# Layer-0 shift's path through the layer-1 context projection: moved from the projection matmuls to the residual rows, with the GpSimd order and mask-job slots adjusted

A Trainium2 kernel in raw Bass, reviewed for correctness before it was run.

## The reference

~~~python
import numpy as np
import jax
import jax.numpy as jnp
def _softmax(x, axis=-1):
    return jax.nn.softmax(x, axis=axis)
def _gelu(x):
    return jax.nn.gelu(x, approximate=True)
def _silu(x):
    return jax.nn.silu(x)
def _sigmoid(x):
    return jax.nn.sigmoid(x)
def _layernorm(x, axis=-1, eps=1e-05):
    m = jnp.mean(x, axis=axis, keepdims=True)
    v = jnp.var(x, axis=axis, keepdims=True)
    return (x - m) / jnp.sqrt(v + eps)
def _scatter_add(tgt, idx, src, axis=0):
    return tgt.at[idx].add(src)
def _segment_sum(src, seg, n):
    return jax.ops.segment_sum(src, seg, n)
kernel_name = 'mk_adj_seq_d2_adj_r2_1f9991'
def setup_inputs(seed: int=0):
    np.random.seed(seed)
    _w = jnp.asarray
    def _rec_inputs():
        import jax
        import jax.numpy as jnp
        _gk = jax.random.key(seed)
        x = 7.22e-05 + 1 * jax.random.normal(jax.random.fold_in(_gk, 1), (16, 512, 256), jnp.float32)
        _a = jax.random.bernoulli(jax.random.fold_in(_gk, 2), 0.0078125, (16, 512, 512))
        _a = jnp.logical_or(_a, jnp.swapaxes(_a, -1, -2))
        _a = jnp.logical_or(_a, jnp.eye(512, dtype=bool))
        adj = _a.astype(jnp.int32)
        return (x, adj)
    x, adj = _rec_inputs()
    def _L0_gnn_setup():
        import jax, jax.numpy as jnp
        import numpy as np
        B, N, E, FF, L = (8, 1024, 256, 128, 2)
        LN_EPS = 1e-05
        SCALE = float(np.sqrt(FF))
        def layer_norm(x, g, b):
            m = jnp.mean(x, axis=-1, keepdims=True)
            v = jnp.mean(jnp.square(x - m), axis=-1, keepdims=True)
            return (x - m) * jax.lax.rsqrt(v + LN_EPS) * g + b
        key = jax.random.key(seed)
        ks = jax.random.split(key, 9)
        s = 0.02
        node_fts = jax.random.normal(ks[0], (B, N, E), jnp.float32)
        rel_edges = jax.random.randint(ks[1], (B, N, N), 0, 2, jnp.int32)
        Wq = jax.random.normal(ks[2], (L, FF, E), jnp.float32) * s
        bq = jnp.zeros((L, FF), jnp.float32)
        Wk = jax.random.normal(ks[3], (L, FF, E), jnp.float32) * s
        bk = jnp.zeros((L, FF), jnp.float32)
        Wc = jax.random.normal(ks[4], (L, E, E), jnp.float32) * s
        ln_g = jnp.ones((L, E), jnp.float32)
        ln_b = jnp.zeros((L, E), jnp.float32)
        return {'node_fts': node_fts, 'rel_edges': rel_edges, 'Wq': Wq, 'bq': bq, 'Wk': Wk, 'bk': bk, 'Wc': Wc, 'ln_g': ln_g, 'ln_b': ln_b}
    _L0_gnn_all = _L0_gnn_setup()
    _L0_gnn_in = {k: v for k, v in _L0_gnn_all.items() if k in ('Wq', 'bq', 'Wk', 'bk', 'Wc', 'ln_g', 'ln_b')}
    del _L0_gnn_all
    def _L1_gnn_setup():
        import jax, jax.numpy as jnp
        import numpy as np
        B, N, D, H = (4, 1024, 256, 8)
        HD = D // H
        EPS = 1e-05
        key = jax.random.key(seed)
        ks = jax.random.split(key, 12)
        x = jax.random.normal(ks[0], (B, N, D), dtype=jnp.float32)
        adj = jax.random.randint(ks[1], (B, N, N), 0, 2, dtype=jnp.int32)
        adj = jnp.maximum(adj, jnp.eye(N, dtype=jnp.int32)[None, :, :])
        s = 1.0 / np.sqrt(D)
        Wq = jax.random.uniform(ks[2], (D, D), jnp.float32, -s, s)
        bq = jnp.zeros((D,), jnp.float32)
        Wk = jax.random.uniform(ks[3], (D, D), jnp.float32, -s, s)
        bk = jnp.zeros((D,), jnp.float32)
        Wv = jax.random.uniform(ks[4], (D, D), jnp.float32, -s, s)
        bv = jnp.zeros((D,), jnp.float32)
        Wo = jax.random.uniform(ks[5], (D, D), jnp.float32, -s, s)
        bo = jnp.zeros((D,), jnp.float32)
        gamma = jnp.ones((D,), jnp.float32)
        beta = jnp.zeros((D,), jnp.float32)
        return {'x': x, 'adj': adj, 'Wq': Wq, 'bq': bq, 'Wk': Wk, 'bk': bk, 'Wv': Wv, 'bv': bv, 'Wo': Wo, 'bo': bo, 'gamma': gamma, 'beta': beta}
    _L1_gnn_all = _L1_gnn_setup()
    _L1_gnn_in = {k: v for k, v in _L1_gnn_all.items() if k in ('Wq', 'bq', 'Wk', 'bk', 'Wv', 'bv', 'Wo', 'bo', 'gamma', 'beta')}
    del _L1_gnn_all
    return {'x': x, 'adj': adj, 'L0_gnn_Wq': _L0_gnn_in['Wq'], 'L0_gnn_bq': _L0_gnn_in['bq'], 'L0_gnn_Wk': _L0_gnn_in['Wk'], 'L0_gnn_bk': _L0_gnn_in['bk'], 'L0_gnn_Wc': _L0_gnn_in['Wc'], 'L0_gnn_ln_g': _L0_gnn_in['ln_g'], 'L0_gnn_ln_b': _L0_gnn_in['ln_b'], 'L1_gnn_Wq': _L1_gnn_in['Wq'], 'L1_gnn_bq': _L1_gnn_in['bq'], 'L1_gnn_Wk': _L1_gnn_in['Wk'], 'L1_gnn_bk': _L1_gnn_in['bk'], 'L1_gnn_Wv': _L1_gnn_in['Wv'], 'L1_gnn_bv': _L1_gnn_in['bv'], 'L1_gnn_Wo': _L1_gnn_in['Wo'], 'L1_gnn_bo': _L1_gnn_in['bo'], 'L1_gnn_gamma': _L1_gnn_in['gamma'], 'L1_gnn_beta': _L1_gnn_in['beta']}
def reference(x, adj, L0_gnn_Wq, L0_gnn_bq, L0_gnn_Wk, L0_gnn_bk, L0_gnn_Wc, L0_gnn_ln_g, L0_gnn_ln_b, L1_gnn_Wq, L1_gnn_bq, L1_gnn_Wk, L1_gnn_bk, L1_gnn_Wv, L1_gnn_bv, L1_gnn_Wo, L1_gnn_bo, L1_gnn_gamma, L1_gnn_beta):
    import jax
    import jax.numpy as jnp
    def _L0_gnn_ref(node_fts, rel_edges, Wq, bq, Wk, bk, Wc, ln_g, ln_b):
        import jax, jax.numpy as jnp
        import numpy as np
        B, N, E, FF, L = (8, 1024, 256, 128, 2)
        LN_EPS = 1e-05
        SCALE = float(np.sqrt(FF))
        def layer_norm(x, g, b):
            m = jnp.mean(x, axis=-1, keepdims=True)
            v = jnp.mean(jnp.square(x - m), axis=-1, keepdims=True)
            return (x - m) * jax.lax.rsqrt(v + LN_EPS) * g + b
        x = node_fts
        mask = rel_edges == 0
        for k in range(L):
            q = jnp.einsum('bnd,fd->bnf', x, Wq[k]) + bq[k]
            kk = jnp.einsum('bnd,fd->bnf', x, Wk[k]) + bk[k]
            scores = jnp.einsum('bof,bif->boi', q, kk) / SCALE
            scores = jnp.where(mask, -10000000000.0, scores)
            attn = jax.nn.softmax(scores, axis=2)
            attn = jnp.where(mask, 0.0, attn)
            ctx = jnp.einsum('boi,bid->bod', attn, x)
            ctx = jnp.einsum('bnd,ed->bne', ctx, Wc[k])
            x = layer_norm(x + ctx, ln_g[k], ln_b[k])
        return x
    def _L1_gnn_ref(x, adj, Wq, bq, Wk, bk, Wv, bv, Wo, bo, gamma, beta):
        import jax, jax.numpy as jnp
        import numpy as np
        B, N, D, H = (4, 1024, 256, 8)
        HD = D // H
        EPS = 1e-05
        b, n, d = x.shape
        scale = 1.0 / np.sqrt(HD).astype(np.float32)
        q = (x @ Wq + bq).reshape(b, n, H, HD)
        k = (x @ Wk + bk).reshape(b, n, H, HD)
        v = (x @ Wv + bv).reshape(b, n, H, HD)
        scores = jnp.einsum('bnhd,bmhd->bhnm', q, k) * scale
        mask = (adj == 0)[:, None, :, :]
        scores = jnp.where(mask, jnp.float32(-jnp.inf), scores)
        attn = jax.nn.softmax(scores, axis=-1)
        h = jnp.einsum('bhnm,bmhd->bnhd', attn, v).reshape(b, n, d)
        h = h @ Wo + bo
        y = h + x
        mu = jnp.mean(y, axis=-1, keepdims=True)
        var = jnp.mean(jnp.square(y - mu), axis=-1, keepdims=True)
        return (y - mu) * jax.lax.rsqrt(var + EPS) * gamma + beta
    x = _L0_gnn_ref(x, adj, L0_gnn_Wq, L0_gnn_bq, L0_gnn_Wk, L0_gnn_bk, L0_gnn_Wc, L0_gnn_ln_g, L0_gnn_ln_b)
    x = _L1_gnn_ref(x, adj, L1_gnn_Wq, L1_gnn_bq, L1_gnn_Wk, L1_gnn_bk, L1_gnn_Wv, L1_gnn_bv, L1_gnn_Wo, L1_gnn_bo, L1_gnn_gamma, L1_gnn_beta)
    return x
_drawn_inputs = setup_inputs
def setup_inputs(seed=0):
    import zlib
    import numpy as np
    out = dict(_drawn_inputs(seed))
    spreads = {'L0_gnn_bq': (0.0, 0.8),
     'L0_gnn_bk': (0.0, 0.8),
     'L0_gnn_ln_g': (1.0, 0.2),
     'L0_gnn_ln_b': (0.0, 0.1),
     'L1_gnn_bq': (0.0, 0.8),
     'L1_gnn_bk': (0.0, 0.8),
     'L1_gnn_bv': (0.0, 0.1),
     'L1_gnn_bo': (0.0, 0.1),
     'L1_gnn_gamma': (1.0, 0.2),
     'L1_gnn_beta': (0.0, 0.1)}
    factors = {'L0_gnn_Wq': 3.66, 'L0_gnn_Wk': 3.491}
    for name, (base, spread) in spreads.items():
        noise = np.random.default_rng([zlib.crc32(name.encode()), seed]).standard_normal(out[name].shape)
        drawn = base * np.exp(spread * noise) if base else spread * noise
        out[name] = jnp.asarray(drawn.astype(out[name].dtype))
    for name, factor in factors.items():
        out[name] = (out[name] * factor).astype(out[name].dtype)
    return out
~~~

## The kernel before

This version passed the check below.

Parts that the change does not touch are left out, as marked.

~~~python
from contextlib import ExitStack
import concourse.bass as bass
from concourse import mybir
P = 128
NB, N, D = 16, 512, 256
F = 128
H, HD = 8, 32
NT = N // P
DC = D // P
LN_EPS = 1e-5
L0_SCALE = float(F) ** -0.5 / 256
L1_SCALE = float(HD) ** -0.5 / 256
MASKED = -1e33
UP = 16.0
NONE_LEFT = 1e28
SUM_FLOOR = 0.5
LOOP_SLOTS = [("H", 3, "i"), ("H", 4, "i"), ("H", 5, "i"), ("L", 0, "i+2"), ("H", 6, "i"), ("H", 7, "i"),
              ("H", 0, "i+1"), ("H", 1, "i+1"), ("H", 2, "i+1"), ("L", 1, "i+2")]
LOOPS = NB - 2
LOOP_TILES = len(LOOP_SLOTS) * NT
TAIL_SLOTS = [("H", h, "i") for h in range(3, 8)] + [("H", h, "i+1") for h in range(8)]
AHEAD = 4
PT_RING = 5
MASKS = 3
SBANKS = 3
LOOP_JOBS = [
# ... lines 27 to 31 left out
    ("XW", (2, 0), "i+2", 0, (8, 10)),
    ("QH", (1, 2), "i+1", 0, (12, 13)),
    ("AV", (0, 1), "i+2", 0, (14, 15, 16, 17)),
    ("V", (0, 2), "i+1", 0, (18, 37)),
    ("QH", (2, 0), "i+1", 1, (19, 21)),
    ("N", None, "i+2", 0, (18,)),
    ("R", None, "i", 1, (22,)),
    ("OG", (1, 2), "i", 1, (22, 24, 26)),
    ("QK", (0, 2), "i+2", 1, (27, 28)),
    ("M", None, "i+3", 0, (29,)),
    ("M", None, "i+3", 1, (32,)),
    ("XW", (1, 0), "i+2", 1, (30, 35)),
    ("WO", (0, 2), "i", 0, (32, 34)),
    ("AV", (1, 2), "i+2", 1, (38, 39, None, None)),
]
PRO_BLOCKS = [
    (3, [("L", 0, 0), ("L", 0, 1)],
     [("X", (0, 1), 0, 0), ("S", None, 0, 0), ("QK", (2, 0), 0, 0), ("XW", (1, 2), 0, 0)],
     [("D", None, 0, 0, (1,)),
      ("QK", (0, 1), 1, 0, (0, 0)),
# ... lines 52 to 82 left out
TAIL_JOBS = [
# ... lines 84 to 99 left out
PRO_TILES = NT * sum(len(slots) for _, slots, _, _ in PRO_BLOCKS)
PROMPT = {("QK", 1, 0, 0), ("QK", 1, 0, 1), ("W", 0, 1, 0), ("AV", 0, 0, 2), ("AV", 0, 0, 3), ("X", 0, 1, 0),
          ("X", 0, 1, 1), ("QK", 0, 1, 0), ("QK", 0, 1, 1), ("AV", 1, 0, 2), ("AV", 1, 0, 3), ("B", 0, 0, 0),
          ("W", 0, 1, 1), ("XW", 0, 1, 0)}
PARTS = {"AV": 4, "OG": 3, "R": 1, "N": 1, "S": 1, "B": 1, "Z": 1, "U": 1, "C": 1, "D": 1, "M": 1}
PRO_SLOTS = sum(len(slots) for _, slots, _, _ in PRO_BLOCKS)
LOOP_COPIES = [(), (3,), (3,), (), (3,), (), (1, 3), (3,), (), ()]
PRO_COPIES, TAIL_COPIES = [(3,)] * (PRO_SLOTS - 3) + [(1, 3)] * 3, [(3,)] * 5 + [(1, 3)] * 8
DVE_COPIES = PRO_COPIES + LOOP_COPIES * LOOPS + TAIL_COPIES
def graph_attention(nc, x, adj, l0, l1, out):
    fp32, fp16, bf16, i32 = mybir.dt.float32, mybir.dt.float16, mybir.dt.bfloat16, mybir.dt.int32
    ALU, ACT = mybir.AluOpType, mybir.ActivationFunctionType
    ALONG = mybir.AxisListType.X
# ... lines 113 to 116 left out
    with ctx:
        def sb(name, shape, dt=fp32):
            return ctx.enter_context(nc.sbuf_tensor(name, shape, dt))
        def sem(name):
            return ctx.enter_context(nc.semaphore(name))
        wq0 = sb("wq0", [P, 2, 2, DC, F], fp16)
        wk0 = sb("wk0", [P, 2, 2, DC, F], fp16)
        wc0 = sb("wc0", [P, 2, 2, DC, D], fp16)
        wq1 = sb("wq1", [P, 2, DC, D], fp16)
        wk1 = sb("wk1", [P, 2, DC, D], fp16)
        wv1 = sb("wv1", [P, 2, DC, D], fp16)
        wo1 = sb("wo1", [P, DC, D])
        wo_h = sb("wo_h", [P, 2, DC, D], fp16)
        bq0 = sb("bq0", [P, 2])
        bk0 = sb("bk0", [P, 2])
        bq1 = sb("bq1", [P, DC])
        bk1 = sb("bk1", [P, DC])
        gain_up = sb("gain_up", [P, 2, DC])
        gain_c = sb("gain_c", [P, 2, DC])
        shift_c = sb("shift_c", [P, 2, DC])
        bx1 = sb("bx1", [P, D], fp16)
        mean_64 = sb("mean_64", [P, P], fp16)
        bv1 = sb("bv1", [P, D])
        bv_wide = sb("bv_wide", [P, DC, P])
        gain = sb("gain", [P, 3, D])
        shift = sb("shift", [P, 3, D])
        ident = sb("ident", [P, P])
        minus_half = sb("minus_half", [P, NT])
        x0 = sb("x0", [P, NT, D])
        x1 = sb("x1", [P, NT, D])
        x2 = sb("x2", [P, NT, D])
        adj_t = sb("adj_t", [P, NT, N], i32)
        masks = [sb(f"mask{n}", [P, NT, N], bf16) for n in range(MASKS)]
        xs = sb("xs", [P, 2, DC, NT, P], fp16)
        ys = sb("ys", [P, 2, DC, NT, P], fp16)
        xt = sb("xt", [P, 2, 2, DC, N], fp16)
        qt0 = sb("qt0", [P, 2, N], fp16)
        kt0 = sb("kt0", [P, 2, N], fp16)
        xw = sb("xw", [P, 2, NT, D], fp16)
        pt_l = sb("pt_l", [P, 2, NT, N], fp16)
        y_l = sb("y_l", [P, NT, D])
        xt2 = sb("xt2", [P, 2, DC, N], fp16)
        parts = sb("parts", [P, DC, 4, N], fp16)
        stack = sb("stack", [P, H, 2, N], fp16)
        v1 = sb("v1", [P, 2, NT, D])
        pt_h = sb("pt_h", [P, PT_RING, NT, N])
        rb = sb("rb", [P, N])
        ot = sb("ot", [P, 2, N])
        ot_h = sb("ot_h", [P, 2, 2, N], fp16)
        y_f = sb("y_f", [P, NT, D])
        masked_s = sb("masked_s", [P, 4, N])
        probs = sb("probs", [P, 4, N])
        nm_l = sb("nm_l", [P, 2, NT])
        nm_h = sb("nm_h", [P, H, NT])
        sum_l = sb("sum_l", [P, 2, NT, 2])
        sum_h = sb("sum_h", [P, H, NT])
        some_l = sb("some_l", [P, NT])
        r_l = sb("r_l", [P, NT])
        r_h = sb("r_h", [P, 4, NT])
        r_wide = ot[:, 1].rearrange("p (t h d) -> p t h d", t=NT, h=4)
        stats = {s: sb(f"stats_{s}", [P, NT, 6]) for s in "LF"}
        moments = {s: sb(f"moments_{s}", [P, NT, 3]) for s in "LF"}
        minus_mean = {s: sb(f"minus_mean_{s}", [P, NT]) for s in "LF"}
        var_eps = {s: sb(f"var_eps_{s}", [P, NT]) for s in "LF"}
        rstd = {s: sb(f"rstd_{s}", [P, NT]) for s in "LF"}
        shift_wide = rb[:].rearrange("p (l c n) -> p l c n", l=2, c=DC)
        bo1 = ot[:, 1, 0:D]
# ... lines 184 to 187 left out
        raw, at = {}, 3 * NT * N
        for name, width in (("wq0", 2 * DC * F), ("wk0", 2 * DC * F), ("wc0", 2 * DC * D),
                            ("wq1", DC * D), ("wk1", DC * D), ("wv1", DC * D)):
            raw[name] = raw_flat[:, at:at + width]
            at += width
        ps_s = [ctx.enter_context(nc.psum_tensor(f"ps_s{n}", [P, N], fp32)) for n in range(SBANKS)]
        ps_t = [ctx.enter_context(nc.psum_tensor(f"ps_t{n}", [P, NT, P], fp32)) for n in range(2)]
        ps_j = [ctx.enter_context(nc.psum_tensor(f"ps_j{n}", [P, N], fp32)) for n in range(3)]
        bounce = nc.dram_tensor("bounce", [DC, 4, HD, 4, N], fp16).ap()
        weights_in = sem("weights_in")
        ident_zero, ident_in, half_in = sem("ident_zero"), sem("ident_in"), sem("half_in")
        mean_in, bo_added, bx1_hi = sem("mean_in"), sem("bo_added"), sem("bx1_hi")
        pt_lo_ready, xw_hi = sem("pt_lo_ready"), sem("xw_hi")
        x_in, x1_in, adj1_in = sem("x_in"), sem("x1_in"), sem("adj1_in")
        adj_in = [sem(f"adj_in{h}") for h in range(2)]
        mask_ready = sem("mask_ready")
        scores_done, masked, exps = sem("scores_done"), sem("masked"), sem("exps")
        transposed, copied_act, copied_dve = sem("transposed"), sem("copied_act"), sem("copied_dve")
        done = {j: sem(f"{j}_done") for j in
                ("QK", "AV", "XW", "Q", "K", "V", "O", "RB", "WO")}
        xs_hi, xs_ready, ys_hi, ys_ready = sem("xs_hi"), sem("xs_ready"), sem("ys_hi"), sem("ys_ready")
# ... lines 209 to 212 left out
        biases0_in, biases_in, bias0_ready = sem("biases0_in"), sem("biases_in"), sem("bias0_ready")
        bias_sums, bias_ready = sem("bias_sums"), sem("bias_ready")
        bias_added = sem("bias_added")
        head_sums, head_added, head_bias_ready = sem("head_sums"), sem("head_added"), sem("head_bias_ready")
# ... lines 217 to 241 left out
        FIRST = 2
# ... lines 243 to 245 left out
        N_BIASES_IN = 3
        N_WEIGHTS_IN = 2 + 2 * 3
# ... lines 248 to 253 left out
        def l_buffer(b, l):
            return 1 if isinstance(b, int) and (b, l) == (1, 0) else l
        def sums_buffer(b, l):
            return b if early(b, 2) else l
        def y_of(b, l):
# ... lines 259 to 300 left out
        def in_pairs(b):
            return b < NB - 1
        def early(count, n):
            return isinstance(count, int) and count < n
        def settle(eng):
            eng.sem_inc(waits_passed, 1)
        def program(walk):
# ... lines 308 to 330 left out
        class block:
            def __init__(self, q0, slots, pre=(), jobs=(), last=(), before=False, after=None, at=0, ahead=AHEAD, prev=None):
                self.q0, self.slots, self.before, self.after, self.at = q0, slots, before, after, at
                self.n, self.ahead, self.prev = len(slots) * NT, ahead, prev
# ... lines 335 to 379 left out
        PART_PAIRS = ((0, 0), (0, 1), (1, 0))
# ... lines 381 to 392 left out
        def _(sp):
            def load_adj(b, h):
                if not early(b, 2):
                    sp.wait_ge(mask_ready, 2 * (0 if early(b, 3) else b - 1) + h + 1)
                    settle(sp)
                sp.dma_start(adj_tile(b, h), adj_v[b][:, 2 * h:2 * h + 2]).then_inc(adj_loaded(b, h)[0], 16)
# ... lines 399 to 405 left out
            def load_x(b):
                if not early(b, 2):
                    sp.wait_ge(y_ready["L"], 2 * nth(0 if early(b, 3) else b - 1, 0) + 2)
                    settle(sp)
                sp.dma_start(x_tile(b)[:], x_v[b]).then_inc(x_loaded(b)[0], 16)
            def turn_x(b, l):
                L = nth(b, l)
# ... lines 413 to 459 left out
            for dst, src in ((bq0, l0["bq"]), (bk0, l0["bk"])):
                sp.dma_start(dst[:], src).then_inc(biases0_in, 16)
            load_x(1)
            load_adj(0, 0)
            load_adj(0, 1)
            for dst, src in ((gain_c[:].rearrange("p l c -> p (l c)"), l0["g_c"]),
                             (shift_c[:].rearrange("p l c -> p (l c)"), l0["b_c"])):
                sp.dma_start(dst, src).then_inc(weights1_in, 16)
            load_layer(1, weights1_in)
            for name, src in (("wq1", l1["Wq"]), ("wk1", l1["Wk"]), ("wv1", l1["Wv"])):
                load_raw(name, src, weights1_in)
            turn_x(1, 0)
            for dst, src in ((bq1, l1["bq"]), (bk1, l1["bk"])):
                sp.dma_start(dst[:], src).then_inc(biases_in, 16)
            sp.dma_start(bv1[:], l1["bv"].partition_broadcast(P)).then_inc(biases_in, 16)
            load_adj(1, 0)
# ... lines 476 to 504 left out
            stack_parts(1, i + 1, (q0 + 6) * NT)
            q0 = slots_before(LOOPS)
            turn_x2(LOOPS + 1)
            stack_parts(0, LOOPS + 1, (q0 + 1) * NT)
            stack_parts(1, LOOPS + 1, (q0 + 5) * NT)
            for t in range(NT):
                sp.wait_ge(last_rows, t + 1)
                sp.dma_start(out_v[NB - 1][:, t], y_f[:, t]).then_inc(last_stored, 16)
            sp.wait_ge(last_stored, 16 * NT)
        @blk.gpsimd
        def _(pool):
            pool.memset(ident[:], 1.0).then_inc(ident_zero, 1)
            pool.memset(minus_half[:], -0.5).then_inc(half_in, 1)
            pool.memset(sum_l[:, :, :, 1:2], SUM_FLOOR).then_inc(floors_in, 1)
            for s in "LF":
                pool.memset(moments[s][:, :, 2:3], LN_EPS).then_inc(floors_in, 1)
            pool.memset(mean_64[:], 1.0 / 64).then_inc(mean_in, 1)
            pool.wait_ge(ident_zero, 1)
            pool.affine_select(out=ident[:], in_=ident[:], compare_op=ALU.is_equal, fill=0.0, base=0,
                               pattern=[[-1, P]], channel_multiplier=1).then_inc(ident_in, 1)
            def rstd_of(s, c):
                pool.wait_ge(moments_ready[s], c + 1)
                pool.tensor_tensor(rstd[s][:], var_eps[s][:], minus_half[:], ALU.pow).then_inc(rstd_ready[s], 1)
            def gain_and_shift(s, c, y, norm, dst):
                g = gain[:, norm:norm + 1, :].to_broadcast([P, NT, D])
                h = shift[:, norm:norm + 1, :].to_broadcast([P, NT, D])
                pool.tensor_tensor(dst[:], y[:], g, ALU.mult).then_inc(gained[s], 1)
                pool.wait_ge(gained[s], c + 1)
                if norm == 1 and early(c, 3):
                    pool.wait_ge(shift_ready, 1)
                pool.tensor_tensor(dst[:], dst[:], h, ALU.add).then_inc(ln_done[s], 1)
            def split(src, dst, high, ready, n):
                src = src[:].rearrange("p t (c k) -> p c t k", c=DC)
                pool.tensor_copy(dst[:, 0], src).then_inc(high, 1)
                if ready is not None:
                    pool.wait_ge(high, n + 1)
                    pool.tensor_tensor(dst[:, 1], src, dst[:, 0], ALU.subtract).then_inc(ready, 1)
            def split_x(b):
                pool.wait_ge(*x_loaded(b))
                settle(pool)
                if not early(b, 2):
                    pool.wait_ge(xt_in, 16 * dma_turn(b - 1, 0))
                    settle(pool)
                split(x_tile(b), xs, xs_hi, xs_ready, b - 1)
            def split_y(b, l):
                rstd_of("L", nth(b, l))
                pool.wait_ge(normed["L"], nth(b, l) + 1)
                settle(pool)
                if b == 0:
                    return
                if b > 1:
                    pool.wait_ge(xt2_in, 16 * (b - 1))
                    settle(pool)
                if l == 1:
                    pool.wait_ge(xt_in, 16 * dma_turn(b, 1))
                    settle(pool)
                split(y_of(b, l), ys, ys_hi, ys_ready, dma_turn(b, l) - 1)
            def layer_norm_l0(b, l, dst):
                split_y(b, l)
                gain_and_shift("L", nth(b, l), y_l, l, dst)
            def low_weights(n, m):
                full, part, width = split_weights[n][m]
                up = y_f[:].rearrange("p t d -> p (t d)")[:, m % 2 * DC * D:m % 2 * DC * D + DC * width]
                pool.wait_ge(scaled, 1)
                pool.wait_ge(weights_hi, 3 + (3 * (n - 1) + m + 1) * DC)
                settle(pool)
                for c in range(DC):
                    at = slice(c * width, (c + 1) * width)
                    last = pool.tensor_scalar(up[:, at], full[:, at], gain_up[:, n - 1, c:c + 1], None, ALU.mult)
                last.then_inc(weights_up, 1)
                pool.wait_ge(weights_up, 1 if n == 1 else m + 2)
                pool.tensor_tensor(part(1), up, part(0), ALU.subtract).then_inc(low_weights_ready, 1)
            def split_wo():
                pool.tensor_scalar(wo1[:], wo1[:], UP, None, ALU.mult).then_inc(wo_up, 1)
                pool.wait_ge(wo_up, 1)
                pool.tensor_copy(wo_h[:, 0], wo1[:]).then_inc(wo_hi, 1)
                pool.wait_ge(wo_hi, 1)
                pool.tensor_tensor(wo_h[:, 1], wo1[:], wo_h[:, 0], ALU.subtract).then_inc(wo_ready, 1)
            def split_o(b, g):
                pool.wait_ge(ot_ready, FIRST + 2 * b + g + 1)
                settle(pool)
# ... lines 586 to 589 left out
                pool.wait_ge(ot_hi, 2 * b + g + 1)
                pool.tensor_tensor(ot_h[:, 1, g], ot[:, g], ot_h[:, 0, g], ALU.subtract).then_inc(ot_lo, 1)
            def residual(b):
                pool.wait_ge(ln_done["L"], 2 * NB if isinstance(b, int) and b == NB - 1 else 2 * b + 3)
                settle(pool)
                pool.tensor_copy(y_f[:], x2[:]).then_inc(xres_ready, 1)
            def finish(b):
                rstd_of("F", b)
                pool.wait_ge(rstd_ready["F"], b + 1)
                settle(pool)
                for t in range(NT):
                    last = pool.tensor_scalar(y_f[:, t], y_f[:, t], minus_mean["F"][:, t:t + 1],
                                              rstd["F"][:, t:t + 1], ALU.add, ALU.mult)
                last.then_inc(normed["F"], 1)
                pool.wait_ge(normed["F"], b + 1)
                gain_and_shift("F", b, y_f, 2, y_f)
                pool.wait_ge(ln_done["F"], b + 1)
                pool.dma_start(out_v[b], y_f[:]).then_inc(out_stored, 16)
                pool.wait_ge(out_stored, 16 * (b + 1))
            split_x(1)
            pool.wait_ge(weights_in, 16 * N_WEIGHTS_IN)
            split_wo()
            pool.tensor_tensor(shift[:, 1], shift[:, 1], bo1, ALU.add).then_inc(bo_added, 1)
            pool.wait_ge(bo_added, 1)
            split_y(0, 0)
            pool.wait_ge(weights_ready, 1)
            low_weights(1, 2)
            gain_and_shift("L", nth(0, 0), y_l, 0, x1)
            low_weights(2, 0)
            low_weights(2, 1)
            split_y(1, 0)
            low_weights(2, 2)
            pool.wait_ge(low_weights_ready, 4)
            pool.tensor_tensor(y_f[:], y_turn, gain[:, 0:1, :].to_broadcast([P, NT, D]), ALU.mult)\
                .then_inc(gained["L"], 1)
            split_y(0, 1)
            pool.wait_ge(y_ready["L"], 2 * nth(0, 1) + 2)
            settle(pool)
            pool.wait_ge(gained["L"], nth(1, 0) + 1)
            pool.tensor_tensor(x1[:], y_f[:], shift[:, 0:1, :].to_broadcast([P, NT, D]), ALU.add)\
                .then_inc(ln_done["L"], 1)
            pool.tensor_tensor(x2[:], y_l[:], gain[:, 1:2, :].to_broadcast([P, NT, D]), ALU.mult)\
                .then_inc(gained["L"], 1)
            split_x(2)
            pool.wait_ge(gained["L"], nth(0, 1) + 1)
            pool.wait_ge(shift_ready, 1)
            pool.tensor_tensor(x2[:], x2[:], shift[:, 1:2, :].to_broadcast([P, NT, D]), ALU.add)\
                .then_inc(ln_done["L"], 1)
            for i in range(LOOPS - 1):
                residual(i)
                layer_norm_l0(i + 1, 1, x2)
                split_o(i, 0)
                layer_norm_l0(i + 2, 0, x1)
                split_x(i + 3)
                split_o(i, 1)
                finish(i)
            residual(LOOPS - 1)
            layer_norm_l0(LOOPS, 1, x2)
            split_o(LOOPS - 1, 0)
            layer_norm_l0(LOOPS + 1, 0, x1)
            split_o(LOOPS - 1, 1)
            finish(LOOPS - 1)
            residual(NB - 2)
            layer_norm_l0(NB - 1, 1, x2)
            split_o(NB - 2, 0)
            split_o(NB - 2, 1)
            finish(NB - 2)
            residual(NB - 1)
            rstd_of("F", NB - 1)
        @blk.tensor
        def _(pe):
            def bank(index, occupants):
                for name, b, l, half in occupants:
                    if name == "B":
                        pe.wait_ge(bias_ready, 1)
                    if name == "Z":
                        pe.wait_ge(head_bias_ready, 1)
# ... lines 667 to 687 left out
            def scores(q, r, kind, n, b, pos):
# ... lines 689 to 701 left out
                else:
                    if r == 0 and n % 4 == 0:
                        pe.wait_ge(stacked[n // 4], 16 * 8 * (b + 1))
                    pe.matmul(dst, stack[:, n, 0, r * P:(r + 1) * P], stack[:, n, 1, :],
                              start=True, stop=True).then_inc(scores_done, 1)
            def split_product(dst, lhs, rhs, chunks=DC, more=False):
                terms = [(a, c, e) for e in range(chunks) for a, c in PART_PAIRS]
                for n, (a, c, e) in enumerate(terms):
# ... lines 710 to 722 left out
            def job(name, banks, b, l, half, before, blk_):
                L = nth(b, l)
# ... lines 725 to 784 left out
                if name == "AV":
                    r = half
                    pe.wait_ge(pt_lo_ready, NT * L + r + 1)
                    if r == 0:
                        pe.wait_ge(xw_ready, 2 * L + 2)
                    out_bank = bank(banks[r // 2], before if r % 2 == 0 else ())
                    at = (r % 2) * D
                    last = split_product(out_bank[:, at:at + D], lambda a, t: pt_l[:, a, t, r * P:(r + 1) * P],
                                         lambda a, t: xw[:, a, t], NT)
                    last.then_inc(done["AV"], 1)
                if name == "XW":
                    wait_xt(pe, b, l)
                    out_bank = bank(banks[half], before)
                    if early(L, 1):
                        pe.wait_ge(weights0_ready, 3)
                    if early(b, 1) and l == 1:
                        pe.wait_ge(bias_ready, 1)
                        pe.wait_ge(low_weights_ready, 1)
                    for t in range(2):
                        at = (2 * half + t) * P
                        last = split_product(out_bank[:, t * D:(t + 1) * D], lambda a, c: xt[:, l_buffer(b, l), a, c, at:at + P],
                                             lambda a, c: wc0[:, a, l, c], more=l == 1)
                        if l == 1:
                            last = pe.matmul(out_bank[:, t * D:(t + 1) * D], mean_64[:], bx1[:],
                                             start=False, stop=True)
                    last.then_inc(done["XW"], 1)
                if name == "QH":
                    wait_xt2(pe, b)
                    if early(b, 1) and half == 0:
                        pe.wait_ge(weights_in, 16 * N_WEIGHTS_IN)
                        pe.wait_ge(low_weights_ready, 4)
                    out_bank = bank(banks[half], before)
                    w = (wq1, wk1)[half]
                    last = split_product(out_bank[:], lambda a, c: w[:, a, c, l * P:(l + 1) * P],
                                         lambda a, c: xt2[:, a, c])
                    last.then_inc(done["QK"[half]], 1)
                if name == "V":
                    wait_xt2(pe, b)
                    out_bank = bank(banks[half], before)
                    for t in range(2):
                        at = (2 * half + t) * P
# ... lines 826 to 868 left out
            def walk(b_):
                for j in b_.pre:
                    job(*j, b_)
                for k in range(b_.n):
# ... lines 873 to 875 left out
                            scores(*t)
                        ahead = []
                    transposes(*b_.tile(k), b_.tile(k - 2))
                    for t in ahead:
                        scores(*t)
                    for j in b_.jobs.get(k, ()):
                        job(*j, b_)
            pe.sem_inc(done["RB"], FIRST)
            pe.wait_ge(ident_in, 1)
            pe.wait_ge(mean_in, 1)
            program(walk)
        @blk.scalar
        def _(act):
            def exp(q, r, kind, n, b, pos):
                tile = NT * q + r
                act.wait_ge(masked, tile + 1)
                if not early(tile, 4):
                    act.wait_ge(transposed, tile - 3)
                nm, total = (nm_l, sum_l[:, :, :, 0]) if kind == "L" else (nm_h, sum_h)
                n = sums_buffer(b, n) if kind == "L" else n
                act.activation(probs[:, r], masked_s[:, r], ACT.Exp, bias=nm[:, n, r:r + 1], scale=-1.0,
                               accum_out=total[:, n, r:r + 1]).then_inc(exps, 1)
            def copy_tile(q, r, kind, n, b, pos):
                act.wait_ge(transposed, NT * q + r + 1)
                dst = (pt_l[:, 0] if kind == "L" else pt_of(b, n))[:, :, r * P:(r + 1) * P]
                act.activation(dst, ps_t[r % 2][:], ACT.Copy).then_inc(copied_act, 1)
            def job(name, banks, b, l, half, before, blk_):
                L = nth(b, l)
                if name == "S":
                    act.wait_ge(weights0_in, 16 * N_WEIGHTS0_IN)
                    for full, part, _ in split_weights[0]:
                        act.activation(part(0), full, ACT.Copy, scale=UP).then_inc(weights_hi, 1)
                    act.wait_ge(bias0_ready, 1)
                if name == "W" and half == 0:
# ... lines 910 to 927 left out
                if name == "QK":
                    act.wait_ge(done["QK"], 2 * L + half + 1)
                    dst, bias = q_and_k(b, l)[half], (bq0, bk0)[half]
                    if early(b, 1) and l == 1:
                        act.wait_ge(bias_ready, 1)
                    act.activation(dst[:, 0], bank, ACT.Identity, bias=bias[:, l:l + 1]).then_inc(qk_hi, 1)
                if name == "XW":
                    act.wait_ge(done["XW"], 2 * L + half + 1)
# ... lines 936 to 938 left out
                if name == "V":
                    act.wait_ge(done["V"], 2 * b + half + 1)
                    act.activation(v1[:, b % 2, 2 * half:2 * half + 2].rearrange("p t d -> p (t d)"), bank, ACT.Copy,
                                   scale=1 / UP).then_inc(v_ready, 1)
                if name == "QH":
                    act.wait_ge(done["QK"[half]], DC * b + l + 1)
# ... lines 945 to 965 left out
            def copy_now(b_, k):
                t = b_.tile(k)
# ... lines 968 to 972 left out
        def _(dve):
# ... lines 974 to 989 left out
            def copy_tile(q, r, kind, n, b, pos):
                dve.wait_ge(transposed, NT * q + r + 1)
                dst = (pt_l[:, 0] if kind == "L" else pt_of(b, n))[:, :, r * P:(r + 1) * P]
                dve.tensor_copy(dst, ps_t[r % 2][:]).then_inc(copied_dve, 1)
            def low_tile(q, r, kind, n, b, pos):
                dve.wait_ge(transposed, NT * q + r + 1)
# ... lines 996 to 998 left out
            def statistics(s, c, y, half):
# ... lines 1000 to 1003 left out
                if half == 1:
# ... lines 1005 to 1011 left out
                    dve.tensor_reduce(var_eps[s][:], moments[s][:, :, 1:3], ALONG, ALU.add)\
                        .then_inc(moments_ready[s], 1)
            def low_part(dst, full, high, ready):
                dve.tensor_tensor(dst, full, high, ALU.subtract).then_inc(ready, 1)
            def low_weights(n, which=range(3)):
                for m, (full, part, width) in enumerate(split_weights[n]):
# ... lines 1018 to 1031 left out
            def make_mask(b, h):
                dve.wait_ge(*adj_loaded(b, h))
                settle(dve)
                dve.tensor_scalar(masks[b % MASKS][:, 2 * h:2 * h + 2], adj_tile(b, h), 0.0, MASKED, ALU.is_equal,
                                  ALU.mult).then_inc(mask_ready, 1)
            def job(name, banks, b, l, half, before, blk_):
                L = nth(b, l)
                if name == "S":
                    low_weights(0)
                    dve.wait_ge(biases0_in, 16 * N_BIASES0_IN)
                    dve.tensor_scalar(bq0[:, 0:1], bq0[:, 0:1], UP, None, ALU.mult)
                    dve.tensor_scalar(bk0[:, 0:1], bk0[:, 0:1], UP, None, ALU.mult).then_inc(bias0_ready, 1)
                    make_mask(0, 0)
                    make_mask(0, 1)
                if name == "D":
                    dve.wait_ge(weights1_in, 16 * N_WEIGHTS1_IN)
                    dve.tensor_scalar(gain_up[:], gain_c[:], UP, None, ALU.mult).then_inc(scaled, 1)
                    dve.tensor_copy(shift_wide, shift_c[:].unsqueeze(3).to_broadcast([P, 2, DC, P]))\
                        .then_inc(wide_ready, 1)
                if name == "B":
                    dve.wait_ge(bias_sums, 1)
                    wide = ps_j[banks[0]][:]
                    sums = wide[:, D:]
                    dve.tensor_tensor(bq0[:, 1:2], bq0[:, 1:2], sums[:, 0:1], ALU.add)
                    dve.tensor_tensor(bk0[:, 1:2], bk0[:, 1:2], sums[:, 1:2], ALU.add).then_inc(bias_added, 1)
                    dve.wait_ge(bias_added, 1)
                    for bias in (bq0[:, 1:2], bk0[:, 1:2]):
                        dve.tensor_scalar(bias, bias, UP, None, ALU.mult)
                    dve.tensor_scalar(bx1[:], wide[:, 0:D], UP, None, ALU.mult).then_inc(bx1_hi, 1)
                    dve.wait_ge(bx1_hi, 1)
                    lower = slice(P // 2, P)
                    dve.scalar_tensor_tensor(bx1[lower], wide[lower, 0:D], UP, bx1[lower], ALU.mult, ALU.subtract)\
                        .then_inc(bias_ready, 1)
                if name == "Z":
                    dve.wait_ge(biases_in, 16 * N_BIASES_IN)
                    dve.wait_ge(head_sums, 1)
                    sums = ps_j[banks[0]]
                    dve.tensor_tensor(bq1[:], bq1[:], sums[:, 0:2], ALU.add)
                    dve.tensor_tensor(bk1[:], bk1[:], sums[:, 2:4], ALU.add).then_inc(head_added, 1)
                    dve.wait_ge(head_added, 1)
                    dve.tensor_scalar(bq1[:], bq1[:], UP, None, ALU.mult)
                    dve.tensor_scalar(bk1[:], bk1[:], UP, None, ALU.mult).then_inc(head_bias_ready, 1)
                if name == "U":
                    dve.wait_ge(bv_sums, 1)
                    dve.tensor_copy(bv_wide[:], ps_j[banks[0]][:, 0:2].unsqueeze(2).to_broadcast([P, DC, P])).then_inc(bv_ready, 1)
                if name == "C":
                    dve.wait_ge(bv_through, 1)
                    dve.wait_ge(bo_added, 1)
                    dve.scalar_tensor_tensor(shift[:, 1], ps_j[banks[0]][:, 0:D], 1 / UP, shift[:, 1], ALU.mult,
                                             ALU.add).then_inc(shift_ready, 1)
                if name == "W" and half:
                    dve.wait_ge(scaled, 1)
# ... lines 1084 to 1096 left out
                if name == "R":
                    g = l
                    G = 2 * b + g
# ... lines 1100 to 1110 left out
                if name == "QK":
                    dve.wait_ge(qk_hi, 2 * L + half + 1)
                    dst, bias = q_and_k(b, l)[half], (bq0, bk0)[half]
                    dve.scalar_tensor_tensor(dst[:, 1], bank, bias[:, l:l + 1], dst[:, 0],
                                             ALU.add, ALU.subtract).then_inc(qk_ready, 1)
                if name == "XW":
                    dve.wait_ge(xw_hi, 2 * L + half + 1)
                    dve.scalar_tensor_tensor(xw[:, 1, nts], two, 1 / UP, xw[:, 0, nts], ALU.mult,
                                             ALU.subtract).then_inc(xw_ready, 1)
                if name == "AV" and half % 2 == 1:
                    if half == 1:
                        dve.wait_ge(done["AV"], NT * L + 2)
                        dve.wait_ge(exps, NT * (blk_.slot_of("L", l, b) + 1))
                        if early(L, 1):
                            dve.wait_ge(floors_in, 3)
                        dve.tensor_reduce(some_l[:], sum_l[:, sums_buffer(b, l)], ALONG, ALU.max).then_inc(some_ready, 1)
                        dve.wait_ge(some_ready, L + 1)
                        dve.reciprocal(r_l[:], some_l[:]).then_inc(r_l_ready, 1)
                        dve.wait_ge(r_l_ready, L + 1)
                        if (b, l) == (1, 0):
                            dve.wait_ge(bo_added, 1)
                        elif not early(L, 1):
                            dve.wait_ge(gained["L"], 1 if (b, l) == (0, 1) else L)
                        if l == 0:
                            dve.wait_ge(*x_loaded(b))
                        else:
                            dve.wait_ge(ln_done["L"], nth(b, 0) + 1)
                    dve.wait_ge(done["AV"], NT * L + half + 1)
                    src = x1 if l else x_tile(b)
                    for t in range(2):
                        nt = half - 1 + t
# ... lines 1142 to 1152 left out
                if name == "OG" and half == 2:
                    g = l
                    dve.wait_ge(done["O"], 2 * (2 * b + g + 1))
                    dve.wait_ge(rb_ready, FIRST + 2 * b + g + 1)
                    dve.tensor_tensor(ot[:, g], ps_j[banks[0]][:], rb[:], ALU.mult).then_inc(ot_ready, 1)
                if name == "WO":
                    dve.wait_ge(done["WO"], 2 * b + half + 1)
                    dve.wait_ge(xres_ready, b + 1)
                    dve.scalar_tensor_tensor(y_f[:, nts], two, 1 / UP, y_f[:, nts], ALU.mult,
                                             ALU.add).then_inc(y_ready["F"], 1)
                    statistics("F", b, y_f, half)
            def walk(b_):
                for j in b_.pre:
                    job(*j, b_)
                for k in range(b_.n):
                    for t in b_.tiles_at(k, b_.ahead - 1):
                        mask(*t)
                    t = b_.tile(k)
# ... lines 1171 to 1181 left out
            for t in range(NT):
                dve.scalar_tensor_tensor(y_f[:, t], y_f[:, t], minus_mean["F"][:, t:t + 1], gain[:, 2],
                                         ALU.add, ALU.mult).then_inc(normed["F"], 1)
            dve.wait_ge(rstd_ready["F"], NB)
            for t in range(NT):
                dve.wait_ge(normed["F"], NB - 1 + t + 1)
                dve.scalar_tensor_tensor(y_f[:, t], y_f[:, t], rstd["F"][:, t:t + 1], shift[:, 2],
                                         ALU.mult, ALU.add).then_inc(last_rows, 1)
def kernel(**inputs):
    import numpy as _np
# ... lines 1192 to 1196 left out
    def dram(name, a):
        a = _np.ascontiguousarray(a)
        arrays[name] = a
        return nc.dram_tensor(name, a.shape, _mybir.dt.from_np(a.dtype), kind="ExternalInput").ap()
# ... lines 1201 to 1227 left out
    out = nc.dram_tensor("out_dram", arrays["x_dram"].shape, _mybir.dt.float32, kind="ExternalOutput").ap()
# ... lines 1229 to 1232 left out
~~~

## The change

The constant that layer 0's LayerNorm shift contributes through `Wc[1]` no longer goes through an extra `mean_64`/`bx1` matmul in every layer-1 XW product. Attention weights sum to one for any row with a neighbour, so the constant is added to the residual `x1` instead, times a per-row factor `has_l` that is min(sum of exps, 1). GpSimd does this in a new `add_bx` step, with `y_f` or `y_l` as scratch. GpSimd's split steps are reordered and the mask jobs move to tiles 33 and 34 to rebalance the engines.

~~~diff
--- before.py
+++ after.py
@@ -37,10 +37,10 @@
     ("N", None, "i+2", 0, (18,)),
     ("R", None, "i", 1, (22,)),
     ("OG", (1, 2), "i", 1, (22, 24, 26)),
     ("QK", (0, 2), "i+2", 1, (27, 28)),
-    ("M", None, "i+3", 0, (29,)),
-    ("M", None, "i+3", 1, (32,)),
+    ("M", None, "i+3", 0, (33,)),
+    ("M", None, "i+3", 1, (34,)),
     ("XW", (1, 0), "i+2", 1, (30, 35)),
     ("WO", (0, 2), "i", 0, (32, 34)),
     ("AV", (1, 2), "i+2", 1, (38, 39, None, None)),
 ]
@@ -133,10 +133,9 @@
         bk1 = sb("bk1", [P, DC])
         gain_up = sb("gain_up", [P, 2, DC])
         gain_c = sb("gain_c", [P, 2, DC])
         shift_c = sb("shift_c", [P, 2, DC])
-        bx1 = sb("bx1", [P, D], fp16)
-        mean_64 = sb("mean_64", [P, P], fp16)
+        bx1 = sb("bx1", [P, D])
         bv1 = sb("bv1", [P, D])
         bv_wide = sb("bv_wide", [P, DC, P])
         gain = sb("gain", [P, 3, D])
         shift = sb("shift", [P, 3, D])
@@ -167,11 +166,13 @@
         masked_s = sb("masked_s", [P, 4, N])
         probs = sb("probs", [P, 4, N])
         nm_l = sb("nm_l", [P, 2, NT])
         nm_h = sb("nm_h", [P, H, NT])
-        sum_l = sb("sum_l", [P, 2, NT, 2])
+        sum_l = sb("sum_l", [P, 2, NT, 3])
         sum_h = sb("sum_h", [P, H, NT])
         some_l = sb("some_l", [P, NT])
+        has_l = sb("has_l", [P, 2, NT])
+        zero = sb("zero", [P, 1])
         r_l = sb("r_l", [P, NT])
         r_h = sb("r_h", [P, 4, NT])
         r_wide = ot[:, 1].rearrange("p (t h d) -> p t h d", t=NT, h=4)
         stats = {s: sb(f"stats_{s}", [P, NT, 6]) for s in "LF"}
@@ -195,9 +196,9 @@
         ps_j = [ctx.enter_context(nc.psum_tensor(f"ps_j{n}", [P, N], fp32)) for n in range(3)]
         bounce = nc.dram_tensor("bounce", [DC, 4, HD, 4, N], fp16).ap()
         weights_in = sem("weights_in")
         ident_zero, ident_in, half_in = sem("ident_zero"), sem("ident_in"), sem("half_in")
-        mean_in, bo_added, bx1_hi = sem("mean_in"), sem("bo_added"), sem("bx1_hi")
+        bo_added, shifted, bx_spread = sem("bo_added"), sem("shifted"), sem("bx_spread")
         pt_lo_ready, xw_hi = sem("pt_lo_ready"), sem("xw_hi")
         x_in, x1_in, adj1_in = sem("x_in"), sem("x1_in"), sem("adj1_in")
         adj_in = [sem(f"adj_in{h}") for h in range(2)]
         mask_ready = sem("mask_ready")
@@ -515,11 +516,12 @@
         def _(pool):
             pool.memset(ident[:], 1.0).then_inc(ident_zero, 1)
             pool.memset(minus_half[:], -0.5).then_inc(half_in, 1)
             pool.memset(sum_l[:, :, :, 1:2], SUM_FLOOR).then_inc(floors_in, 1)
+            pool.memset(zero[:], 0.0).then_inc(floors_in, 1)
+            pool.memset(sum_l[:, :, :, 2:3], 1.0).then_inc(floors_in, 1)
             for s in "LF":
                 pool.memset(moments[s][:, :, 2:3], LN_EPS).then_inc(floors_in, 1)
-            pool.memset(mean_64[:], 1.0 / 64).then_inc(mean_in, 1)
             pool.wait_ge(ident_zero, 1)
             pool.affine_select(out=ident[:], in_=ident[:], compare_op=ALU.is_equal, fill=0.0, base=0,
                                pattern=[[-1, P]], channel_multiplier=1).then_inc(ident_in, 1)
             def rstd_of(s, c):
@@ -531,9 +533,9 @@
                 pool.tensor_tensor(dst[:], y[:], g, ALU.mult).then_inc(gained[s], 1)
                 pool.wait_ge(gained[s], c + 1)
                 if norm == 1 and early(c, 3):
                     pool.wait_ge(shift_ready, 1)
-                pool.tensor_tensor(dst[:], dst[:], h, ALU.add).then_inc(ln_done[s], 1)
+                pool.tensor_tensor(dst[:], dst[:], h, ALU.add).then_inc(shifted if norm == 0 else ln_done[s], 1)
             def split(src, dst, high, ready, n):
                 src = src[:].rearrange("p t (c k) -> p c t k", c=DC)
                 pool.tensor_copy(dst[:, 0], src).then_inc(high, 1)
                 if ready is not None:
@@ -558,8 +560,20 @@
                 if l == 1:
                     pool.wait_ge(xt_in, 16 * dma_turn(b, 1))
                     settle(pool)
                 split(y_of(b, l), ys, ys_hi, ys_ready, dma_turn(b, l) - 1)
+            def add_bx(b, dst):
+                if early(b, 1):
+                    pool.wait_ge(bias_ready, 1)
+                    settle(pool)
+                pool.wait_ge(shifted, b + 1)
+                spread = (y_f if early(b, 2) else y_l)[:]
+                for t in range(NT):
+                    last = pool.tensor_scalar(spread[:, t], bx1[:], zero[:], has_l[:, b % 2, t:t + 1], ALU.add, ALU.mult)
+                last.then_inc(bx_spread, 1)
+                pool.wait_ge(bx_spread, b + 1)
+                last = pool.tensor_tensor(dst[:], dst[:], spread, ALU.add)
+                last.then_inc(ln_done["L"], 1)
             def layer_norm_l0(b, l, dst):
                 split_y(b, l)
                 gain_and_shift("L", nth(b, l), y_l, l, dst)
             def low_weights(n, m):
@@ -614,8 +628,10 @@
             split_y(0, 0)
             pool.wait_ge(weights_ready, 1)
             low_weights(1, 2)
             gain_and_shift("L", nth(0, 0), y_l, 0, x1)
+            add_bx(0, x1)
+            pool.wait_ge(ln_done["L"], 1)
             low_weights(2, 0)
             low_weights(2, 1)
             split_y(1, 0)
             low_weights(2, 2)
@@ -626,9 +642,10 @@
             pool.wait_ge(y_ready["L"], 2 * nth(0, 1) + 2)
             settle(pool)
             pool.wait_ge(gained["L"], nth(1, 0) + 1)
             pool.tensor_tensor(x1[:], y_f[:], shift[:, 0:1, :].to_broadcast([P, NT, D]), ALU.add)\
-                .then_inc(ln_done["L"], 1)
+                .then_inc(shifted, 1)
+            add_bx(1, x1)
             pool.tensor_tensor(x2[:], y_l[:], gain[:, 1:2, :].to_broadcast([P, NT, D]), ALU.mult)\
                 .then_inc(gained["L"], 1)
             split_x(2)
             pool.wait_ge(gained["L"], nth(0, 1) + 1)
@@ -639,16 +656,18 @@
                 residual(i)
                 layer_norm_l0(i + 1, 1, x2)
                 split_o(i, 0)
                 layer_norm_l0(i + 2, 0, x1)
+                split_o(i, 1)
                 split_x(i + 3)
-                split_o(i, 1)
+                add_bx(i + 2, x1)
                 finish(i)
             residual(LOOPS - 1)
             layer_norm_l0(LOOPS, 1, x2)
             split_o(LOOPS - 1, 0)
             layer_norm_l0(LOOPS + 1, 0, x1)
             split_o(LOOPS - 1, 1)
+            add_bx(LOOPS + 1, x1)
             finish(LOOPS - 1)
             residual(NB - 2)
             layer_norm_l0(NB - 1, 1, x2)
             split_o(NB - 2, 0)
@@ -797,17 +816,13 @@
                     out_bank = bank(banks[half], before)
                     if early(L, 1):
                         pe.wait_ge(weights0_ready, 3)
                     if early(b, 1) and l == 1:
-                        pe.wait_ge(bias_ready, 1)
                         pe.wait_ge(low_weights_ready, 1)
                     for t in range(2):
                         at = (2 * half + t) * P
                         last = split_product(out_bank[:, t * D:(t + 1) * D], lambda a, c: xt[:, l_buffer(b, l), a, c, at:at + P],
-                                             lambda a, c: wc0[:, a, l, c], more=l == 1)
-                        if l == 1:
-                            last = pe.matmul(out_bank[:, t * D:(t + 1) * D], mean_64[:], bx1[:],
-                                             start=False, stop=True)
+                                             lambda a, c: wc0[:, a, l, c])
                     last.then_inc(done["XW"], 1)
                 if name == "QH":
                     wait_xt2(pe, b)
                     if early(b, 1) and half == 0:
@@ -881,9 +896,8 @@
                     for j in b_.jobs.get(k, ()):
                         job(*j, b_)
             pe.sem_inc(done["RB"], FIRST)
             pe.wait_ge(ident_in, 1)
-            pe.wait_ge(mean_in, 1)
             program(walk)
         @blk.scalar
         def _(act):
             def exp(q, r, kind, n, b, pos):
@@ -1056,13 +1070,9 @@
                     dve.tensor_tensor(bk0[:, 1:2], bk0[:, 1:2], sums[:, 1:2], ALU.add).then_inc(bias_added, 1)
                     dve.wait_ge(bias_added, 1)
                     for bias in (bq0[:, 1:2], bk0[:, 1:2]):
                         dve.tensor_scalar(bias, bias, UP, None, ALU.mult)
-                    dve.tensor_scalar(bx1[:], wide[:, 0:D], UP, None, ALU.mult).then_inc(bx1_hi, 1)
-                    dve.wait_ge(bx1_hi, 1)
-                    lower = slice(P // 2, P)
-                    dve.scalar_tensor_tensor(bx1[lower], wide[lower, 0:D], UP, bx1[lower], ALU.mult, ALU.subtract)\
-                        .then_inc(bias_ready, 1)
+                    dve.tensor_copy(bx1[:], wide[:, 0:D]).then_inc(bias_ready, 1)
                 if name == "Z":
                     dve.wait_ge(biases_in, 16 * N_BIASES_IN)
                     dve.wait_ge(head_sums, 1)
                     sums = ps_j[banks[0]]
@@ -1121,10 +1131,12 @@
                     if half == 1:
                         dve.wait_ge(done["AV"], NT * L + 2)
                         dve.wait_ge(exps, NT * (blk_.slot_of("L", l, b) + 1))
                         if early(L, 1):
-                            dve.wait_ge(floors_in, 3)
-                        dve.tensor_reduce(some_l[:], sum_l[:, sums_buffer(b, l)], ALONG, ALU.max).then_inc(some_ready, 1)
+                            dve.wait_ge(floors_in, 5)
+                        if l == 0:
+                            dve.tensor_reduce(has_l[:, b % 2], sum_l[:, sums_buffer(b, l), :, 0:3:2], ALONG, ALU.min)
+                        dve.tensor_reduce(some_l[:], sum_l[:, sums_buffer(b, l), :, 0:2], ALONG, ALU.max).then_inc(some_ready, 1)
                         dve.wait_ge(some_ready, L + 1)
                         dve.reciprocal(r_l[:], some_l[:]).then_inc(r_l_ready, 1)
                         dve.wait_ge(r_l_ready, L + 1)
                         if (b, l) == (1, 0):
~~~

## The check

The check is the build for the chip, then a run in the instruction-level simulator with its race detector on. The run must end, and the outputs must be finite and agree with the reference within bounds. The ways it can end:

A. it passes
B. a data race: two accesses to the same memory (SBUF, PSUM or DRAM) that nothing orders, a PSUM bank conflict among them
C. a semaphore race: a wait that different increments can meet, or an increment or clear that is not ordered with a wait and can change what the wait sees
D. deadlock or hang: instructions wait on each other for ever, whether the build finds the cycle, the simulator stops, or the run times out
E. NaN or inf turns up in an output or on the way
F. wrong values: finite, but they differ from the reference by more than the check allows
G. a read of memory that was never written or still holds another tile's data, or an access out of bounds
H. the build refuses the kernel: no space, an operand or instruction that the hardware rules do not allow, or a check of the builder such as low-precision accumulation
I. the chip stops the program with an error

## The review, before the run

**Scratch `y_l` (batches 2 to 15).** This is the riskiest reuse. `gained["L"]` frees `y_l` for DVE before `add_bx` writes it. The next L product after (b,0) is (b,1). Its AV job waits at half 1 on `dve.wait_ge(ln_done["L"], nth(b, 0) + 1)` before it writes `y_l`. That increment now comes from the last instruction of `add_bx`, which reads the scratch. The (b,0) readers on GpSimd are `split` and the gain multiply, both earlier there, and `add_bx` first waits `shifted >= b+1`. Closed.

**Scratch `y_f` (batches 0 and 1).**
- For batch 0, `low_weights(1, 2)` used `y_f` earlier on the same engine. The later `low_weights(2, 0)` is held by the new `pool.wait_ge(ln_done["L"], 1)`.
- For batch 1, `y_f` holds (1,0) times its gain. It is overwritten only after `shifted >= 2`, when `x1` has been formed. `residual(0)` then waits `ln_done >= 3`.

**Counts.**
- `shifted`: 1 for (0,0), 2 for (1,0), then i+3 in trip i. `add_bx(i+2)` waits i+3.
- `bx_spread` goes up once per batch and is waited at b+1.
- `ln_done["L"]` keeps its order: 1, 2, 3, then 2i+4 and 2i+5 per trip. `residual(i+1)` needs 2i+5.
- Tail: 29 after trip 12, then 30, 31, 32. The residuals wait 29, 31 and 32.
- `floors_in` has five increments and DVE waits 5 at the first AV.
- `add_bx` runs for b = 0, 1, 2..14 and 15, so all 16 batches are covered.

**`has_l`.** DVE writes slot `b % 2` before the statistics whose `moments_ready` GpSimd waits on in `rstd_of`. The write has no increment of its own but precedes incremented DVE work, as `bq0` already does in job S. Reuse for b+2 follows AV(b,1), which waited on `add_bx(b)`. `zero` and the column of ones are ordered through `floors_in`, then DVE, then `moments_ready`.

**`bx1`.** One DVE copy from PSUM signals `bias_ready`. GpSimd waits on it at batch 0, and PE still waits on it before reusing bank B. ACT's own wait for the scaled `bq0`/`bk0` remains. PE's XW wait is no longer needed, because PE no longer reads `bx1`.

**Numerics.** The old path scaled by UP, and XW divides by UP, so the unscaled `wide` is right. All partitions hold the same row, because `shift_wide` is broadcast. The largest exp in a row is about 1, so `has_l` is 1 for rows with neighbours, and every row has its diagonal. Layer 0 and layer 1 share the mask. In the code shown, only the layer-1 AV residual reads `x1`. The transposed operand comes from the normalised `y`.

**Shapes and rules.** `0:3:2` on a width of 3 gives columns 0 and 2, and `0:2` keeps the floor. Two fp32 `[P,1]` scalars on GpSimd match the form already in `finish`. No PSUM operand reaches GpSimd. Dropping `more` lets the last split product set its stop flag. SBUF sums to about 207,300 bytes per partition, against about 212,992 usable by the Trainium skill's SBUF page.

**Mask jobs.** Batch i's last mask read is near tile 20 of trip i, and the new mask is first needed near tile 9 of the next trip. Tiles 33 and 34 fit. `load_adj` still waits on `mask_ready`.

**Deadlock.** `split_o(i, 1)` needs OG near tile 26. `split_x(i+3)` needs the (i+2,0) rows done near tile 17. Both precede AV(i+2,1) at tile 39, which needs `add_bx`.

The place least to be trusted is the prologue. GpSimd now stops in `add_bx(0)` for job B before it computes `rstd` for (1,0). That would hang if job N for (1,0) stood before B. B must precede QK(0,1) and the whole (0,1) chain, while N(1,0) follows AV(1,0). The hidden schedule very probably has B first, but the code shown does not prove it.

A 0.85, B 0.04, C 0.01, D 0.05, E 0.01, F 0.02, G 0.01, H 0.01, I 0.00

Forecast: A

## The result

The version passed the check.

## An earlier try

An earlier version of this change failed with a data race:

~~~text
RaceCondition: Single-core race (core 0)
WRITE(y_f) without proper synchronization with prior op READ(y_f) which is Pool instruction #30, but this WRITE is only synchronized with Pool instructions through #29.
Prior Instruction I-1341 :  PL TensorTensor wait:S[shifted]>=1 out=[dt.float32@x1_set:[[1024, 128], [1, 1024]]] in=[dt.float32@x1_set:[[1024, 128], [1, 1024]], dt.float32@y_f_set:[[1024, 128], [1, 1024]]] op=AluOpType.add  update:S[ln_done_L]++1
Current Instruction I-1345 :  PL TensorScalarPtr out=[dt.float32@y_f_set:[[1024, 128], [1, 256]]] in=[dt.float32@pt_h_set+8192:[[10240, 128], [1, 256]], dt.float32@gain_up_set+2:[[4, 128], [1, 1]]] op0=AluOpType.mult reverse0=False op1=AluOpType.bypass reverse1=False apply_transpose=False is_tensor_scalar_addr=False is_scalar_tensor_tensor=False is_tensor_tensor_scan=False negate_second_output=False 
~~~

From that version to this one:

~~~diff
--- before.py
+++ after.py
@@ -559,24 +559,24 @@
                     settle(pool)
                 if l == 1:
                     pool.wait_ge(xt_in, 16 * dma_turn(b, 1))
                     settle(pool)
                 split(y_of(b, l), ys, ys_hi, ys_ready, dma_turn(b, l) - 1)
             def add_bx(b, dst):
                 if early(b, 1):
                     pool.wait_ge(bias_ready, 1)
                     settle(pool)
+                pool.wait_ge(shifted, b + 1)
                 spread = (y_f if early(b, 2) else y_l)[:]
                 for t in range(NT):
                     last = pool.tensor_scalar(spread[:, t], bx1[:], zero[:], has_l[:, b % 2, t:t + 1], ALU.add, ALU.mult)
                 last.then_inc(bx_spread, 1)
                 pool.wait_ge(bx_spread, b + 1)
-                pool.wait_ge(shifted, b + 1)
                 last = pool.tensor_tensor(dst[:], dst[:], spread, ALU.add)
                 last.then_inc(ln_done["L"], 1)
             def layer_norm_l0(b, l, dst):
                 split_y(b, l)
                 gain_and_shift("L", nth(b, l), y_l, l, dst)
             def low_weights(n, m):
                 full, part, width = split_weights[n][m]
                 up = y_f[:].rearrange("p t d -> p (t d)")[:, m % 2 * DC * D:m % 2 * DC * D + DC * width]
                 pool.wait_ge(scaled, 1)
@@ -624,18 +624,19 @@
             pool.wait_ge(weights_in, 16 * N_WEIGHTS_IN)
             split_wo()
             pool.tensor_tensor(shift[:, 1], shift[:, 1], bo1, ALU.add).then_inc(bo_added, 1)
             pool.wait_ge(bo_added, 1)
             split_y(0, 0)
             pool.wait_ge(weights_ready, 1)
             low_weights(1, 2)
             gain_and_shift("L", nth(0, 0), y_l, 0, x1)
             add_bx(0, x1)
+            pool.wait_ge(ln_done["L"], 1)
             low_weights(2, 0)
             low_weights(2, 1)
             split_y(1, 0)
             low_weights(2, 2)
             pool.wait_ge(low_weights_ready, 4)
             pool.tensor_tensor(y_f[:], y_turn, gain[:, 0:1, :].to_broadcast([P, NT, D]), ALU.mult)\
                 .then_inc(gained["L"], 1)
             split_y(0, 1)
             pool.wait_ge(y_ready["L"], 2 * nth(0, 1) + 2)
~~~

## Why

The earlier try marks the most dangerous place: `y_f` as scratch in the prologue. Its `add_bx(0, x1)` ended in a GpSimd add that reads `y_f`. `low_weights(2, 0)` followed and wrote `up`, which is a view of `y_f`. The tool names the two as "WRITE(y_f) without proper synchronization with prior op READ(y_f)". The offset `gain_up_set+2` fits `gain_up[:, n - 1, c:c + 1]` with n = 2 and c = 0.

Both instructions are on GpSimd, so program order alone did not count. The waits in `low_weights` before that write concern `scaled` and `weights_hi`, and neither says that the add is done. "only synchronized with Pool instructions through #29" fits the `bx_spread` wait, which covers the last spread instruction and not the add after it.

The version now adds `pool.wait_ge(ln_done["L"], 1)`. In `gain_and_shift`, norm 0 now increments `shifted`, so the first `ln_done["L"]` comes from that very add.

The other repair moves `pool.wait_ge(shifted, b + 1)` ahead of the spread writes. It matters for batch 1. There `x1` is formed from `y_f` by the add that increments `shifted`, and `add_bx(1, x1)` then overwrites `y_f`. In the old order the write could have met that read. The shown run stopped earlier, so this second race was not run.

For batches 2 to 15 the scratch is `y_l`, since `y_f` then carries the residual and WO rows. `gained["L"]` is already up when `add_bx` writes `y_l`, so that semaphore cannot hold off the next DVE write. The wait that does is `dve.wait_ge(ln_done["L"], nth(b, 0) + 1)`, in the layer-1 AV job. By the counts, `add_bx(i + 2)` gives `ln_done["L"]` = 2i + 5. With b = i + 2 that is 2b + 1, the value awaited. Had `ln_done` stayed on the shift add, the residual could have read `x1` without the constant, or while it was being updated.

Batch 1 could not have used `y_l`. The rows of (0,1) are still there, and `x2` is formed from them after `add_bx(1, x1)`.

`has_l` has two slots. DVE writes one before the statistics that raise `moments_ready`, and GpSimd waits on that in `rstd_of`. Batch b+2 reuses the slot after AV of (b,1), which has waited for `add_bx(b)`.

`floors_in` now has five increments and is awaited at 5. If the increments land in code order, the old 3 would have covered the floor, `zero` and the ones. The `LN_EPS` columns would not have been ordered by that wait.

The numbers hold because the slice `0:3:2` takes the sum and the column of ones. A slice that included the 0.5 floor would have halved the constant. `bx1` is no longer multiplied by `UP`, which is right because it no longer passes through XW's 1/`UP`.

The run also ended, so GpSimd's stop in `add_bx(0)` for `bias_ready` does not close a cycle in this schedule.

Some things stay open. No run isolates the new mask slots or the GpSimd reordering. `adj` always holds its diagonal, so a row with `has_l` = 0 was not run. Nothing shown says whether the change saves time.

## On a chip

The pass does not show time: each batch gains four `tensor_scalar` and one `tensor_tensor` on GpSimd, which shares SBUF ports with VectorE by the skill pages. The Trainium skill's page "ScalarE: Activation LUTs" measured up to 165 ULP of error for exp on inputs in [1,2), and says that an input of exactly 0 takes a per-function constant, which it does not give for exp; so nothing shown says how near to 1 `has_l` comes on a chip for a row with a single neighbour, and no chip run is shown.

## The review in hindsight

The forecast was right. The deciding step was to find, for each scratch buffer, the wait that covers its last read: "is held by the new `pool.wait_ge(ln_done["L"], 1)`" names exactly the line that closes the earlier race. The review also saw that `y_l` is held by `ln_done["L"]`, whose increment had moved to the end of `add_bx`, and it worked the counts through to the tail.

One argument was thin. For batch 0 it wrote "`low_weights(1, 2)` used `y_f` earlier on the same engine" and gave no wait. The earlier try shows that the detector rejects same-engine order by itself for two such GpSimd instructions. What covers that read is `pool.wait_ge(gained[s], c + 1)` in `gain_and_shift`, or the `shifted` wait in `add_bx`: both increments come from instructions later than the subtract in `low_weights`.

The doubt about job B in the prologue was fair with the schedule left out. The completed run settles it.

## What to carry to other kernels

When a buffer gains a second life as scratch, find its last reader on each engine and its next writer, and name the wait between them even when both are on one engine. A wait on an intermediate step does not cover the instruction after it, as the earlier race here shows. When a semaphore's increment moves to a later instruction, recount every waiter and check that the order of increments is unchanged.
